# A change to a kernel

A Trainium2 kernel in Tile for eight cores. Each change is traced through the code before it is run; then its result is given, and at the end why.

## The inputs

From the reference program:

~~~python
kernel_name = 'mk_prb_d1_jaxref_r4_eceb4e'
~~~

The reference program's inputs, by name, type and shape, before any split over the cores:

~~~text
L0_attn_x: bfloat16 [4, 2048, 256]
L0_attn_Wq_down: bfloat16 [256, 1024]
L0_attn_Wk_down: bfloat16 [256, 1024]
L0_attn_Wv_down: bfloat16 [256, 1024]
L0_attn_Wq_up_c: bfloat16 [64, 8]
L0_attn_Wq_up_e: bfloat16 [64, 8]
L0_attn_Wk_up_c: bfloat16 [64, 8]
L0_attn_Wk_up_e: bfloat16 [64, 8]
L0_attn_Wv_up: bfloat16 [64, 16]
L0_attn_Wc: bfloat16 [256, 256]
L0_ffn_W_fc: bfloat16 [1024, 256]
L0_ffn_ln_w: bfloat16 [1024]
L0_ffn_ln_b: bfloat16 [1024]
L0_ffn_W_proj: bfloat16 [256, 1024]
~~~

## The kernel

This version passes the check below.

~~~python
import math
import numpy as np
import ml_dtypes
import concourse.bass as bass
from concourse import mybir
F32 = mybir.dt.float32
BF16 = mybir.dt.bfloat16
I32 = mybir.dt.int32
U16 = mybir.dt.uint16
ACTF = mybir.ActivationFunctionType
ALU = mybir.AluOpType
AX = mybir.AxisListType
ET = mybir.EngineType
from concourse.libnrt import CoreAddress, get_dma_mask_from_physical, logical_to_physical_core_id
GROUPS = [list(range(8))]
T, C, H, L, DH = 2048, 256, 16, 64, 16
HID = 1024
LN_EPS = 1e-5
CHUNKS = [(512, 512), (256, 256), (0, 256)]
SHIFT_K = 0.0783 / 16 * 0.3133
SR = 24
LAG = 3
BIG = 3.3e38
ZMAX = 1e27
WARM = 0.967
def input_shard_spec():
    return {"L0_attn_x": (("core_a", "core_b"), None, None)}
def _tables():
    inv = 1.0 / 10000.0 ** (np.arange(0, 8, 2, dtype=np.float32) / 8)
    inv8 = np.concatenate([inv, inv])
    j, e, pp = np.meshgrid(np.arange(16), np.arange(2), np.arange(64), indexing="ij")
    ktok = (128 * j + 2 * pp + e).ravel()
    fr = ktok[None, :].astype(np.float32) * inv8[:, None]
    kt = np.zeros((32, 2048), np.float32)
    kt[0:8] = 1.0
    kt[8:16] = np.cos(fr)
    kt[16:24] = np.sin(fr)
    kt[SR] = 1.0
    qts = []
    for r in range(2):
        tok = 2 * np.arange(1024) + r
        fr = tok[None, :].astype(np.float32) * inv8[:, None]
        qt = np.zeros((32, 2, 1024), np.float32)
        qt[0:8, 0] = 1.0
        qt[8:16, 0] = qt[16:24, 0] = np.cos(fr)
        qt[8:16, 1] = qt[16:24, 1] = np.sin(fr)
        qt[SR, 1] = -0.8 * np.sqrt(2.0 * np.log(tok + 1.0))
        qts.append(np.tile(qt, (4, 1, 1)))
    e, pp, m = np.meshgrid(np.arange(2), np.arange(64), np.arange(64), indexing="ij")
    masks = np.stack(
        [((pp < m) | ((pp == m) & (e <= r))).reshape(128, 64) for r in range(2)]
    ).astype(np.float32)
    m, jj, e, pp = np.meshgrid(np.arange(128), np.arange(2), np.arange(2), np.arange(64), indexing="ij")
    late = np.stack(
        [(128 * jj + 2 * pp + e > 2 * m + r).reshape(128, 256) for r in range(2)]
    ).astype(np.float32) * -1e30
    row = np.arange(128)
    same = (row[:, None] // 32) == (row[None, :] // 32)
    d = row % 32
    blk = (same & (d[:, None] < 16)).astype(np.float32)
    sel = (same & (d[:, None] < 16) & (d[None, :] == SR)).astype(np.float32) * SHIFT_K
    kone = (d == SR).astype(np.float32)[:, None]
    bf = lambda a: np.ascontiguousarray(a).astype(ml_dtypes.bfloat16)
    return dict(
        kt=bf(np.tile(kt, (4, 1))), qt=bf(np.stack(qts)), mask=bf(masks), ident=bf(np.eye(128)),
        late=bf(late), cst=np.ascontiguousarray(np.concatenate([sel, kone], 1)).astype(np.float32), blk=bf(blk),
    )
def _fills(q0, Qn):
    dia = {j: q0 + Qn - 64 * j for j in range(q0 // 64, (q0 + Qn) // 64)}
    odd = [j for j in dia if j % 2]
    even = [j for j in dia if j % 2 == 0]
    full = [(j, 0, Qn) for j in range(q0 // 64)]
    fills = []
    if Qn == 512:
        fills.append([even.pop(0)])
        fills.append([odd.pop(0)])
    for j in odd:
        room = 512 - dia[j]
        mate = next((k for k in even if dia[k] <= room), None)
        fills.append([j] if mate is None else [j, mate])
        if mate is not None:
            even.remove(mate)
    fills += [[j] for j in even]
    fills = [[(j, 64 * j - q0, dia[j]) for j in f] for f in fills]
    for f in fills:
        while full and sum(s[2] for s in f) + Qn <= 512:
            f.append(full.pop(0))
    per = 512 // Qn
    for k in range(0, len(full), per):
        fills.append(full[k : k + per])
    return fills
def kernel(tc, ins, outs):
    nc = tc.nc
    out = outs[0]
    dr = {k: nc.inline_tensor(v, name="tb_" + k) for k, v in _tables().items()}
    pid = nc.partition_id()
    r = pid % 2
    from collections import deque
    from contextlib import ExitStack
    with ExitStack() as es:
        P1 = es.enter_context(tc.sbuf_pool(name="p1", bufs=1))
        PW = es.enter_context(tc.sbuf_pool(name="pw", bufs=2))
        PS = es.enter_context(tc.psum_pool(name="ps", bufs=1))
        def sb(shape, dt, name, **kw):
            return P1.tile(shape, dt, name=name, **kw)
        flip = [0]
        def ps_S(dt=F32):
            nb_ = 3 - flip[0] % 2
            flip[0] += 1
            return PS.tile([128, nb_ * (512 if dt == F32 else 1024)], dt, name=f"S{nb_}", tag=f"S{nb_}", bufs=1)
        def ps_M(shape, dt=F32):
            return PS.tile(shape, dt, name="M", tag="M", bufs=2)
        es.enter_context(
            tc.manual_schedule(engines={ET.PE, ET.Activation, ET.DVE, ET.Pool})
        )
        dma, adma = nc.sync.dma_start, nc.scalar.dma_start
        V, A, Q = nc.vector, nc.scalar, nc.gpsimd
        ev = {}
        for c, (q0, Qn) in enumerate(CHUNKS):
            for t2 in range(0, Qn // 128, 2):
                ev[c, t2] = sb([128, 4, 2, 2, C], BF16, f"every{c}_{t2}")
        x = ins["L0_attn_x"]
        xsb = [sb([128, 4, 2, C], BF16, f"x{hf}") for hf in range(2)]
        def load_x(hf, q):
            i0 = 4 * hf + 2 * q
            src = x[0, 256 * i0 : 256 * i0 + 512, :].rearrange("(i p e) c -> p i e c", i=2, e=2)
            dma(out=xsb[hf][:, 2 * q : 2 * q + 2, :, :], in_=src)
        R1 = sb([128, 8192], BF16, "R1")
        R2 = sb([128, 8192], BF16, "R2")
        R3 = sb([128, 4160], BF16, "R3")
        wd = {
            nm: R1[:, 2048 * k : 2048 * k + 2048].rearrange("p (h l) -> p h l", h=2) for k, nm in enumerate("kqv")
        }
        xn = [
            R1[:, 6144:8192].rearrange("p (i e c) -> p i e c", i=4, e=2),
            R2[:, 0:2048].rearrange("p (i e c) -> p i e c", i=4, e=2),
        ]
        wdTv = R2[:, 2048:4096].rearrange("p (a b) -> p a b", a=8)
        tern_neg = R2[:, 4096:6144]
        lb = R2[:, 6144:7168].rearrange("p (t n) -> p t n", t=8)
        wfc = R3[:, 0:2048].rearrange("p (t d) -> p t d", t=8)
        wfcT = R3[:, 2080:4128].rearrange("p (a b) -> p a b", a=2)
        fraw = R3[:].bitcast(F32)[:, 0:2064].rearrange("p (i n) -> p i n", i=8)
        G = [R1[:, 1024 * t : 1024 * t + 1024].rearrange("p (k n) -> p k n", k=2) for t in range(8)]
        G2 = [R2[:, 1024 * t : 1024 * t + 1024].rearrange("p (k n) -> p k n", k=2) for t in range(8)]
        def load_wd(nm, a, b):
            src = ins[f"L0_attn_W{nm}_down"].rearrange("(h p) l -> p h l", p=128)
            (adma if (a, b) == (0, 1) else dma)(
                out=wd[nm][:, :, 256 * a : 256 * b], in_=src[:, :, 256 * a : 256 * b]
            )
        ident = sb([128, 128], BF16, "ident")
        u = {}
        def load_u(nm, eng):
            w = ins["L0_attn_W" + nm]
            u[nm] = sb([128, w.shape[1]], BF16, "u_" + nm)
            with nc.allow_non_contiguous_dma(reason="small up-projections"):
                for a in range(2):
                    eng(out=u[nm][64 * a : 64 * a + 64, :], in_=w[:, :])
        cst = sb([128, 129], F32, "cst")
        blk = sb([128, 128], BF16, "blk")
        pdma = nc.gpsimd.dma_start
        load_x(1, 0)
        adma(out=ident[:], in_=dr["ident"][:, :])
        load_wd("k", 0, 1)
        load_u("k_up_e", pdma)
        load_u("k_up_c", pdma)
        load_x(1, 1)
        load_wd("q", 0, 1)
        load_u("q_up_e", dma)
        load_u("q_up_c", adma)
        load_u("v_up", pdma)
        dma(out=cst[:], in_=dr["cst"][:, :])
        dma(out=blk[:], in_=dr["blk"][:, :])
        sel, kone = cst[:, 0:128], cst[:, 128:129]
        kt_tab = sb([128, 2048], BF16, "kt_tab")
        qt_tab = sb([128, 2, 1024], BF16, "qt_tab")
        dma(out=kt_tab[:, 1024:2048], in_=dr["kt"][:, 1024:2048])
        def load_qtabs(k):
            dma(
                out=qt_tab[:, :, 512 * k : 512 * k + 512],
                in_=dr["qt"][bass.ds(r, 1), :, :, 512 * k : 512 * k + 512].rearrange("o p t n -> (o p) t n"),
            )
        load_qtabs(1)
        load_x(0, 0)
        load_wd("v", 0, 4)
        mask = sb([128, 64], BF16, "mask")
        dma(out=mask[:], in_=dr["mask"][bass.ds(r, 1), :, :].rearrange("o p n -> (o p) n"))
        load_x(0, 1)
        load_wd("k", 1, 4)
        load_wd("q", 1, 4)
        dma(out=kt_tab[:, 0:1024], in_=dr["kt"][:, 0:1024])
        dma(out=wfc, in_=ins["L0_ffn_W_fc"].rearrange("(t p) d -> p t d", p=128))
        wpj = sb([128, 2, HID], BF16, "wpj")
        dma(out=wpj[:], in_=ins["L0_ffn_W_proj"].rearrange("(t p) h -> p t h", p=128))
        load_qtabs(0)
        lnw = sb([128, 8], BF16, "lnw")
        lnb = sb([128, 8], BF16, "lnb")
        with nc.allow_non_contiguous_dma(reason="small vectors"):
            dma(out=lnw[:], in_=ins["L0_ffn_ln_w"].rearrange("(t p) -> p t", p=128))
            dma(out=lnb[:], in_=ins["L0_ffn_ln_b"].rearrange("(t p) -> p t", p=128))
        wc = sb([128, 2, C], BF16, "wc")
        dma(out=wc[:], in_=ins["L0_attn_Wc"].rearrange("(h p) c -> p h c", p=128))
        ones = sb([128, 128], BF16, "ones")
        ones_f = sb([128, 128], F32, "ones_f")
        warm = sb([128, 1], F32, "warm")
        mhalf = sb([128, 4], F32, "mhalf")
        Q.memset(mhalf[:], -0.5)
        dummy = sb([128, 512], BF16, "dummy")
        Q.memset(ones[:], 1.0)
        Q.memset(dummy[:], 0.0)
        Q.memset(warm[:], 0.0)
        A.activation(warm[:], warm[:], ACTF.Exp)
        ubk = sb([128, 2, 32], BF16, "ubk")
        ubq = sb([128, 2, 2, 32], BF16, "ubq")
        ubv = sb([128, 2, 16], BF16, "ubv")
        Q.memset(ubk[:], 0.0)
        Q.memset(ubq[:], 0.0)
        Q.memset(ubv[:], 0.0)
        vaug = sb([128, 16, H, 17], BF16, "vaug")
        def rot(eng, dst, src):
            s_ = src.rearrange("p (m t) -> p m t", t=2)
            d_ = dst.rearrange("p (m t) -> p m t", t=2)
            eng.tensor_scalar(out=d_[:, :, 0], in0=s_[:, :, 1], scalar1=-1.0, scalar2=None, op0=ALU.mult)
            eng.tensor_copy(out=d_[:, :, 1], in_=s_[:, :, 0])
        def build_ubk(eng):
            for a in range(2):
                pr = slice(64 * a, 64 * a + 64)
                eng.tensor_copy(out=ubk[pr, a, 0:8], in_=u["k_up_c"][pr, :])
                eng.tensor_copy(out=ubk[pr, a, 8:16], in_=u["k_up_e"][pr, :])
                rot(eng, ubk[pr, a, 16:24], u["k_up_e"][pr, :])
        def build_ubq(eng):
            for a in range(2):
                pr = slice(64 * a, 64 * a + 64)
                eng.tensor_copy(out=ubq[pr, 0, a, 0:8], in_=u["q_up_c"][pr, :])
                for o in (8, 16):
                    eng.tensor_copy(out=ubq[pr, 0, a, o : o + 8], in_=u["q_up_e"][pr, :])
                    rot(eng, ubq[pr, 1, a, o : o + 8], u["q_up_e"][pr, :])
        xnT = [sb([128, 2, 512], BF16, f"xnT{k}") for k in range(4)]
        xqT = [sb([128, 2, 512], BF16, f"xqT{hf}") for hf in range(2)]
        st = sb([128, 16, 6], F32, "st")
        mv = sb([128, 16, 2], F32, "mv")
        rs = sb([128, 16], F32, "rs")
        nb = sb([128, 16], F32, "nb")
        def ln_stats(hf, q, mid=None):
            for i in (2 * q, 2 * q + 1):
                for e in range(2):
                    k = 8 * hf + 2 * i + e
                    V.bn_stats(out=st[:, k, :], in_=xsb[hf][:, i, e, :])
                if mid is not None:
                    mid()
                    mid = None
                for e in range(2):
                    k = 8 * hf + 2 * i + e
                    V.bn_aggr(out=mv[:, k, :], in_=st[:, k, :])
            sl = slice(8 * hf + 4 * q, 8 * hf + 4 * q + 4)
            Q.tensor_scalar(out=rs[:, sl], in0=mv[:, sl, 1], scalar1=LN_EPS, scalar2=None, op0=ALU.add)
            Q.tensor_tensor(out=rs[:, sl], in0=rs[:, sl], in1=mhalf[:], op=ALU.pow)
        def ln_bias(hf, q):
            sl = slice(8 * hf + 4 * q, 8 * hf + 4 * q + 4)
            V.scalar_tensor_tensor(
                out=nb[:, sl], in0=mv[:, sl, 0], scalar=-1.0, in1=rs[:, sl], op0=ALU.mult, op1=ALU.mult
            )
        def ln_apply(hf, q, on_act):
            for i in (2 * q, 2 * q + 1):
                for e in range(2):
                    k = 8 * hf + 2 * i + e
                    if on_act:
                        A.activation(
                            xn[hf][:, i, e, :], xsb[hf][:, i, e, :], ACTF.Identity,
                            bias=nb[:, k : k + 1], scale=rs[:, k : k + 1],
                        )
                    else:
                        V.tensor_scalar(
                            out=xn[hf][:, i, e, :], in0=xsb[hf][:, i, e, :],
                            scalar1=mv[:, k, 0:1], scalar2=rs[:, k : k + 1], op0=ALU.subtract, op1=ALU.mult,
                        )
        vcopy = lambda o, i: V.tensor_copy(out=o, in_=i)
        acopy = lambda o, i: A.copy(out=o, in_=i)
        def x_transposes(k, ps, evict):
            hf, q = k // 2, k % 2
            for ch in range(2):
                for i in range(2):
                    for e in range(2):
                        o = ps[ch][:, 256 * i : 256 * i + 256].rearrange("c (j e p) -> c j e p", j=2, e=2)[:, :, e, :]
                        nc.tensor.transpose(o, xn[hf][:, 2 * q + i, e, 128 * ch : 128 * ch + 128], ident[:])
            for ch in range(2):
                evict[ch](xnT[k][:, ch, :], ps[ch])
        def xq_copy(k):
            hf, q = k // 2, k % 2
            for ch in range(2):
                v = xnT[k][:, ch, :].rearrange("c (j e p) -> c j e p", j=4, e=2)
                V.tensor_copy(
                    out=xqT[hf][:, ch, 256 * q : 256 * q + 256].rearrange("c (j p) -> c j p", j=4),
                    in_=v[:, :, bass.ds(r, 1), :].rearrange("c j o p -> c j (o p)"),
                )
        weffk = sb([128, 4, 2, 128], BF16, "weffk")
        weffq = sb([128, 4, 2, 2, 128], BF16, "weffq")
        wveff = sb([128, 2, C], BF16, "wveff")
        selk = sb([128, 4, 128], BF16, "selk")
        def fold_T(g, ps, copy):
            t = [PW.tile([128, 2, 256], BF16, name=f"wdT{nm}") for nm in "kq"]
            for n_, nm in enumerate("kq"):
                for a in range(2):
                    for ch in range(2):
                        o = 256 * a + 128 * ch
                        nc.tensor.transpose(
                            ps[n_][:, o : o + 128],
                            wd[nm][:, ch, 256 * g + 128 * a : 256 * g + 128 * a + 128], ident[:],
                        )
                copy[n_](t[n_][:].rearrange("p a c -> p (a c)"), ps[n_])
            return t
        def fold_k(g, t, ps, copy):
            for ch in range(2):
                for a in range(2):
                    nc.tensor.matmul(
                        ps[:, 128 * ch + 64 * a : 128 * ch + 64 * a + 64],
                        lhsT=t[0][:, a, 128 * ch : 128 * ch + 128],
                        rhs=ubk[:].rearrange("p a d -> p (a d)"), start=True, stop=True,
                    )
            copy(weffk[:, g, :, :].rearrange("p h d -> p (h d)"), ps[:, 0:256])
        def fold_q(g, t, ps, copy):
            for ch in range(2):
                for a in range(2):
                    nc.tensor.matmul(
                        ps[:, 256 * ch : 256 * ch + 256].rearrange("p (t d) -> p t d", t=2)[:, :, 64 * a : 64 * a + 64],
                        lhsT=t[1][:, a, 128 * ch : 128 * ch + 128],
                        rhs=ubq[:].rearrange("p t a d -> p t (a d)"), start=True, stop=True,
                    )
            copy(weffq[:, g, :, :, :].rearrange("p h t d -> p (h t d)"), ps[:, 0:512])
        def shift_tasks(g):
            s_ = {}
            def a():
                ab = PW.tile([128, 256], BF16, name="wabs", bufs=1)
                V.tensor_single_scalar(
                    ab[:].bitcast(U16), weffk[:, g, :, :].rearrange("p h d -> p (h d)").bitcast(U16), 0x7FFF,
                    op=ALU.bitwise_and,
                )
                s_["ab"] = ab
            def b():
                ps = ps_M([128, 512])
                for ch in range(2):
                    nc.tensor.matmul(
                        ps[:, 0:1], lhsT=s_["ab"][:, 128 * ch : 128 * ch + 128], rhs=ones[:, 0:1],
                        start=(ch == 0), stop=(ch == 1),
                    )
                s_["a1"] = PW.tile([128, 1], BF16, name="a1")
                V.tensor_copy(out=s_["a1"][:], in_=ps[:, 0:1])
            def c():
                ps = ps_M([128, 512])
                nc.tensor.matmul(ps[:, 0:1], lhsT=blk[:], rhs=s_["a1"][:], start=True, stop=True)
                a2 = PW.tile([128, 1], F32, name="a2")
                V.tensor_copy(out=a2[:], in_=ps[:, 0:1])
                V.tensor_scalar(out=selk[:, g, :], in0=sel, scalar1=a2[:], scalar2=None, op0=ALU.mult)
            return [a, b, c]
        def fold_v_T(half, copy):
            ps = ps_M([128, 1024], BF16)
            for a in range(4):
                lt = 4 * half + a
                for ch in range(2):
                    nc.tensor.transpose(
                        ps[:, 256 * a + 128 * ch : 256 * a + 128 * ch + 128],
                        wd["v"][:, ch, 128 * lt : 128 * lt + 128], ident[:],
                    )
            copy(wdTv[:, 4 * half : 4 * half + 4, :].rearrange("p a b -> p (a b)"), ps[:])
        def fold_v(copy):
            ps = ps_M([128, 512])
            for ch in range(2):
                for lt in range(8):
                    nc.tensor.matmul(
                        ps[:, 256 * ch + 32 * lt : 256 * ch + 32 * lt + 32],
                        lhsT=wdTv[:, lt, 128 * ch : 128 * ch + 128], rhs=ubv[:].rearrange("p a d -> p (a d)"),
                        start=True, stop=True,
                    )
            copy(wveff[:].rearrange("p h c -> p (h c)"), ps[:])
        ready = set()
        KT = [[sb([128, 512], BF16, f"KT{g}_{k}") for k in range(4)] for g in range(4)]
        QT = [[sb([128, 512], BF16, f"QT{g}_{k}") for k in range(2)] for g in range(4)]
        def k_task(g, k, ps=None):
            def f():
                p_ = ps_M([128, 512])[:] if ps is None else ps
                for ch in range(2):
                    nc.tensor.matmul(
                        p_, lhsT=weffk[:, g, ch, :], rhs=xnT[k][:, ch, :], start=(ch == 0), stop=(ch == 1)
                    )
                V.scalar_tensor_tensor(
                    out=KT[g][k][:], in0=p_, scalar=kone, in1=kt_tab[:, 512 * k : 512 * k + 512],
                    op0=ALU.add, op1=ALU.mult,
                )
                ready.add(("k", g, k))
            return f
        def q_tasks(g, k, ps=None, act=False, mid=None):
            s_ = {}
            tab = qt_tab[:, :, 512 * k : 512 * k + 512]
            def a():
                p_ = ps_M([128, 512])[:] if ps is None else ps[0]
                for ch in range(2):
                    nc.tensor.matmul(
                        p_, lhsT=weffq[:, g, ch, 0, :], rhs=xqT[k][:, ch, :], start=(ch == 0), stop=(ch == 1)
                    )
                s_["ab"] = PW.tile([128, 512], BF16, name="qab")
                s_["t1"] = PW.tile([128, 512], BF16, name="qt1")
                if act:
                    A.activation(s_["ab"][:], p_, ACTF.Abs)
                    V.tensor_tensor(out=s_["t1"][:], in0=p_, in1=tab[:, 0, :], op=ALU.mult)
                else:
                    qp = PW.tile([128, 512], BF16, name="qp", bufs=1)
                    V.tensor_copy(out=qp[:], in_=p_)
                    V.tensor_single_scalar(s_["ab"][:].bitcast(U16), qp[:].bitcast(U16), 0x7FFF, op=ALU.bitwise_and)
                    V.tensor_tensor(out=s_["t1"][:], in0=qp[:], in1=tab[:, 0, :], op=ALU.mult)
            def b():
                p_ = ps_M([128, 512])[:] if ps is None else ps[1]
                for ch in range(2):
                    nc.tensor.matmul(
                        p_, lhsT=weffq[:, g, ch, 1, :], rhs=xqT[k][:, ch, :], start=(ch == 0), stop=False
                    )
                if mid is not None:
                    mid()
                nc.tensor.matmul(p_, lhsT=selk[:, g, :], rhs=s_["ab"][:], start=False, stop=True)
                t2 = PW.tile([128, 512], BF16, name="qt2", bufs=1)
                V.tensor_tensor(out=t2[:], in0=p_, in1=tab[:, 1, :], op=ALU.mult)
                V.tensor_tensor(out=QT[g][k][:], in0=s_["t1"][:], in1=t2[:], op=ALU.add)
                ready.add(("q", g, k))
            return [a, b]
        def v_task(j0, act=False):
            def f():
                ps = ps_M([128, 512])
                cp = acopy if act else vcopy
                for a in range(2):
                    j = j0 + a
                    for ch in range(2):
                        nc.tensor.matmul(
                            ps[:, 256 * a : 256 * a + 256],
                            lhsT=xnT[j // 4][:, ch, 128 * (j % 4) : 128 * (j % 4) + 128],
                            rhs=wveff[:, ch, :], start=(ch == 0), stop=(ch == 1),
                        )
                cp(vaug[:, j0 : j0 + 2, :, 0:16], ps[:].rearrange("p (j h d) -> p j h d", j=2, d=16))
                ready.update({("v", j0), ("v", j0 + 1)})
            return f
        wpP = sb([128, 8, 257], BF16, "wpP")
        bw = sb([128, C], F32, "bw")
        cs = sb([128, C], F32, "cs")
        base = sb([128, 8, C], F32, "xb")
        def ternary_tasks(w, nm):
            s_ = sb([128, 4], F32, "abs_" + nm)
            th = sb([128, 2], F32, "th_" + nm)
            sl = [slice(512 * k, 512 * k + 512) for k in range(4)]
            def red(k):
                return lambda: V.tensor_reduce(
                    out=s_[:, k : k + 1], in_=w[:, sl[k]], axis=AX.X, op=ALU.add, apply_absolute_value=True
                )
            def thr():
                ps = ps_M([128, 512])
                V.tensor_reduce(out=th[:, 0:1], in_=s_[:], axis=AX.X, op=ALU.add)
                nc.tensor.matmul(ps[:, 0:1], lhsT=ones_f[:], rhs=th[:, 0:1], start=True, stop=True)
                V.tensor_scalar(
                    out=th[:, 0:1], in0=ps[:, 0:1], scalar1=0.5 / (HID * C), scalar2=0.5e-6, op0=ALU.mult, op1=ALU.add
                )
                V.tensor_scalar(out=th[:, 1:2], in0=th[:, 0:1], scalar1=-1.0, scalar2=None, op0=ALU.mult)
            def quant(k):
                def f():
                    V.tensor_scalar(
                        out=tern_neg[:, sl[k]], in0=w[:, sl[k]], scalar1=th[:, 1:2], scalar2=None, op0=ALU.is_lt
                    )
                    V.scalar_tensor_tensor(
                        out=w[:, sl[k]], in0=w[:, sl[k]], scalar=th[:, 0:1], in1=tern_neg[:, sl[k]],
                        op0=ALU.is_gt, op1=ALU.subtract,
                    )
                return f
            return [red(k) for k in range(4)] + [thr] + [quant(k) for k in range(4)]
        def fc_T(ch):
            def f():
                ps = ps_M([128, 1024], BF16)
                for t in range(8):
                    nc.tensor.transpose(
                        ps[:, 128 * t : 128 * t + 128], wfc[:, t, 128 * ch : 128 * ch + 128], ident[:]
                    )
                V.tensor_copy(out=wfcT[:, ch, :], in_=ps[:])
            return f
        def pj_T(t0):
            def f():
                ps = ps_M([128, 1024], BF16)
                for a in range(4):
                    for dc in range(2):
                        nc.tensor.transpose(
                            ps[:, 256 * a + 128 * dc : 256 * a + 128 * dc + 128],
                            wpj[:, dc, 128 * (t0 + a) : 128 * (t0 + a) + 128], ident[:],
                        )
                V.tensor_copy(
                    out=wpP[:, t0 : t0 + 4, 0:256], in_=ps[:].rearrange("p (a b) -> p a b", a=4)
                )
            return f
        def pj_bias_a():
            for t in range(8):
                V.tensor_scalar(
                    out=lb[:, t, :], in0=ones[:], scalar1=lnb[:, t : t + 1], scalar2=None, op0=ALU.mult
                )
        def pj_bias_b():
            ps = ps_M([128, 512])
            for t in range(8):
                nc.tensor.matmul(ps[:, 0:256], lhsT=lb[:, t, :], rhs=wpP[:, t, 0:256], start=(t == 0), stop=(t == 7))
            V.tensor_copy(out=bw[:], in_=ps[:, 0:256])
        def pj_bias_c(hf):
            def f():
                for i in range(4 * hf, 4 * hf + 4):
                    V.tensor_tensor(
                        out=base[:, i, :],
                        in0=xsb[i // 4][:, i % 4, bass.ds(r, 1), :].rearrange("p o c -> p (o c)"),
                        in1=bw[:], op=ALU.add,
                    )
            return f
        def pj_scale():
            for t in range(8):
                V.tensor_scalar(
                    out=wpP[:, t, 0:256], in0=wpP[:, t, 0:256], scalar1=lnw[:, t : t + 1], scalar2=None, op0=ALU.mult
                )
            Q.memset(wpP[:, :, 256:257], 1.0)
        def pj_sum():
            ps = ps_M([128, 512])
            for t in range(8):
                nc.tensor.matmul(ps[:, 0:256], lhsT=ones[:], rhs=wpP[:, t, 0:256], start=(t == 0), stop=(t == 7))
            V.tensor_copy(out=cs[:], in_=ps[:, 0:256])
        def gelu_step(units):
            ps = ps_S()
            for b, (t, k) in enumerate(units):
                for ch in range(2):
                    nc.tensor.matmul(
                        ps[:, 512 * b : 512 * b + 512], lhsT=wfcT[:, ch, 128 * t : 128 * t + 128],
                        rhs=xqT[k][:, ch, :], start=(ch == 0), stop=(ch == 1),
                    )
            n = len(units)
            t0, k0 = units[0]
            o = 1024 * t0 + 512 * k0
            A.activation(R1[:, o : o + 512 * n], ps[:, 0 : 512 * n], ACTF.Gelu)
        def square(u0):
            def f():
                o = 512 * u0
                Q.tensor_tensor(out=R2[:, o : o + 512], in0=R1[:, o : o + 512], in1=R1[:, o : o + 512], op=ALU.mult)
            return f
        def ffn_out(i):
            def f():
                ps = ps_M([128, 512])
                k, o = i // 4, 128 * (i % 4)
                for t in range(8):
                    nc.tensor.matmul(
                        ps[:, 0:257], lhsT=G[t][:, k, o : o + 128], rhs=wpP[:, t, :],
                        start=(t == 0), stop=(t == 7), skip_group_check=True,
                    )
                for t in range(8):
                    nc.tensor.matmul(
                        ps[:, 257:258], lhsT=G2[t][:, k, o : o + 128], rhs=ones[:, 0:1],
                        start=(t == 0), stop=(t == 7), skip_group_check=True,
                    )
                V.tensor_copy(out=fraw[:, i, :], in_=ps[:, 0:258])
            return f
        def ffn_stats(k):
            sl = slice(4 * k, 4 * k + 4)
            mu, var, y, mr = (sb([128, 4], F32, f"f_{n_}{k}") for n_ in ("mu", "var", "rs", "mr"))
            def f():
                V.tensor_scalar(out=mu[:], in0=fraw[:, sl, 256], scalar1=1.0 / HID, scalar2=None, op0=ALU.mult)
                V.tensor_tensor(out=var[:], in0=mu[:], in1=mu[:], op=ALU.mult)
                V.scalar_tensor_tensor(
                    out=var[:], in0=fraw[:, sl, 257], scalar=1.0 / HID, in1=var[:], op0=ALU.mult, op1=ALU.subtract
                )
                V.tensor_scalar(out=var[:], in0=var[:], scalar1=0.0, scalar2=LN_EPS, op0=ALU.max, op1=ALU.add)
                Q.tensor_tensor(out=y[:], in0=var[:], in1=mhalf[:], op=ALU.pow)
            def fin():
                V.scalar_tensor_tensor(
                    out=mr[:], in0=mu[:], scalar=-1.0, in1=y[:], op0=ALU.mult, op1=ALU.mult
                )
                for i in range(4):
                    b_ = base[:, 4 * k + i, :]
                    V.scalar_tensor_tensor(
                        out=b_, in0=fraw[:, 4 * k + i, 0:256], scalar=y[:, i : i + 1], in1=b_, op0=ALU.mult, op1=ALU.add
                    )
                    V.scalar_tensor_tensor(
                        out=b_, in0=cs[:], scalar=mr[:, i : i + 1], in1=b_, op0=ALU.mult, op1=ALU.add
                    )
                ready.add(("base", k))
            return [f, fin]
        def all_fills():
            return deque(
                (c, g, h, f) for c, ch in enumerate(CHUNKS) for g in range(4) for f in _fills(*ch) for h in range(4)
            )
        acc = PS.tile([128, 512], F32, name="acc", tag="A", bufs=1)
        av, done = {}, {}
        total = {c: len(_fills(*CHUNKS[c])) * 4 for c in range(len(CHUNKS))}
        def scores(step):
            ps = ps_S()
            for b, (c, g, h, segs) in enumerate(step):
                o = 512 * b
                for j, qo, w in segs:
                    q = CHUNKS[c][0] + qo
                    assert ("k", g, j // 4) in ready and ("q", g, q // 512) in ready, (c, g, h, j)
                    nc.tensor.matmul(
                        ps[:, o : o + w],
                        lhsT=KT[g][j // 4][32 * h : 32 * h + 32, 128 * (j % 4) : 128 * (j % 4) + 128],
                        rhs=QT[g][q // 512][32 * h : 32 * h + 32, q % 512 : q % 512 + w],
                        start=True, stop=True,
                    )
                    o += w
            return ps
        pbuf = [sb([128, 3 - k % 2, 576], BF16, f"P{k}") for k in range(6)]
        for p_ in pbuf:
            Q.memset(p_[:, :, 0:64], 0.0)
        def exps(step, ps):
            p = next(q_ for q_ in pbuf if q_.shape[1] >= len(step))
            pbuf.remove(p)
            pbuf.append(p)
            widths = [sum(s_[2] for s_ in f[3]) for f in step]
            b = 0
            while b < len(step):
                e = b
                while e < len(step) and widths[e] == widths[b]:
                    e += 1
                src = ps[:].rearrange("p (b n) -> p b n", n=512)[:, b:e, 0 : widths[b]]
                A.activation(p[:, b:e, 64 : 64 + widths[b]], src, ACTF.Exp, scale=0.25)
                b = e
            return p
        def masks(step, p, fast):
            eng = Q if step[-1][0] == 0 else V
            where = []
            for b, (c, g, h, segs) in enumerate(step):
                o = 64
                offs = []
                for j, qo, w in segs:
                    if 64 * j >= CHUNKS[c][0]:
                        offs.append(o)
                    o += w
                where.append(offs)
            b = 0
            while b < len(step):
                e = b + 1
                while e < len(step) and where[e] == where[b]:
                    e += 1
                for o in where[b]:
                    t = p[:, b:e, o : o + 64]
                    mk = mask[:].unsqueeze(1).broadcast_to([128, e - b, 64])
                    if fast:
                        eng.tensor_tensor(out=t, in0=t, in1=mk, op=ALU.mult)
                    else:
                        V.scalar_tensor_tensor(out=t, in0=t, scalar=BIG, in1=mk, op0=ALU.min, op1=ALU.mult)
                b = e
        def avs(step, p):
            for b, (c, g, h, segs) in enumerate(step):
                nt = CHUNKS[c][1] // 128
                if (c, g) not in av:
                    av[c, g] = acc[:, 0 : 68 * nt].rearrange("p (t h d) -> p t h d", t=nt, h=4)
                    done[c, g] = 0
                o = 64
                for k, (j, qo, w) in enumerate(segs):
                    assert ("v", j) in ready, (c, g, h, j)
                    back = qo % 128
                    assert back == 0 or k == 0
                    for a in range(qo - back, qo + w, 128):
                        first = done[c, g] == 0 and k == 0 and a == qo - back
                        nc.tensor.matmul(
                            av[c, g][:, a // 128, h, :],
                            lhsT=p[:, b, o + a - qo : o + a - qo + 128], rhs=vaug[:, j, 4 * g + h, :],
                            start=first, stop=False, skip_group_check=True,
                        )
                    o += w
                done[c, g] += 1
                if done[c, g] == total[c]:
                    finish_group(c, g)
        yb = {}
        def finish_group(c, g):
            nt = CHUNKS[c][1] // 128
            a = av[c, g]
            if c not in yb:
                yb[c] = sb([128, nt, 4, 4, 16], BF16, f"y{c}")
            rr = PW.tile([128, nt, 4], F32, name=f"rr{nt}")
            V.reciprocal(out=rr[:], in_=a[:, :, :, 16])
            zo = CHUNKS[c][0] // 8 + 4 * nt * g
            zz = zall[:, zo : zo + 4 * nt].rearrange("p (t h) -> p t h", h=4)
            V.tensor_tensor(
                out=yb[c][:, :, g, :, :], in0=a[:, :, :, 0:16],
                in1=rr[:].unsqueeze(3).broadcast_to([128, nt, 4, 16]), op=ALU.mult,
            )
            if g == 3:
                for t2 in range(0, nt, 2):
                    late_tasks.extend(out_tasks(c, t2))
            V.scalar_tensor_tensor(out=zz, in0=a[:, :, :, 16], scalar=1e-3, in1=rr[:], op0=ALU.mult, op1=ALU.add)
        late_tasks = deque()
        zall = sb([128, 128], F32, "zall")
        def out_tasks(c, t2):
            q0, Qn = CHUNKS[c]
            yT = sb([128, 2, 2, 128], BF16, f"yT{c}_{t2}", tag="yT", bufs=2)
            osb = sb([128, 2, C], BF16, f"osb{c}_{t2}", tag="osb", bufs=2)
            def a():
                ps = ps_M([128, 1024], BF16)
                for t in range(2):
                    for hf in range(2):
                        nc.tensor.transpose(
                            ps[:, 256 * t + 128 * hf : 256 * t + 128 * hf + 128],
                            yb[c][:, t2 + t, 2 * hf : 2 * hf + 2, :, :].rearrange("p g h d -> p (g h d)"), ident[:],
                        )
                V.tensor_copy(out=yT[:].rearrange("p a b n -> p (a b n)"), in_=ps[:, 0:512])
            def b():
                assert ("base", q0 // 512) in ready
                ps = ps_M([128, 512])
                for t in range(2):
                    for hf in range(2):
                        nc.tensor.matmul(
                            ps[:, 256 * t : 256 * t + 256], lhsT=yT[:, t, hf, :], rhs=wc[:, hf, :],
                            start=(hf == 0), stop=(hf == 1),
                        )
                i = q0 // 128 + t2
                V.tensor_tensor(
                    out=osb[:].rearrange("p a b -> p (a b)"), in0=ps[:],
                    in1=base[:, i : i + 2, :].rearrange("p a b -> p (a b)"), op=ALU.add,
                )
                send(c, t2, osb)
            return [a, b]
        allflags = sb([1, 8, 8], I32, "allflags")
        cc = None
        sems = {}
        def open_exchange(stack, extra, n):
            nonlocal cc
            cc = stack.enter_context(
                tc.collective(replica_groups=GROUPS, shared_outs=[e[:] for e in ev.values()] + extra, sems=len(ev) + n)
            )
            sems.clear()
            sems.update(zip([*ev, "flag"], cc.sems))
        cstack = es.enter_context(ExitStack())
        open_exchange(cstack, [allflags[:]], 1)
        def send(c, t2, osb):
            e, recv = ev[c, t2], sems[c, t2]
            for arm in tc.SwitchCoreId([ET.Pool, ET.SP] + ([ET.Activation] if c == 2 else []), n=128):
                me = arm.logical % 8
                node = arm.logical - me
                phys = [logical_to_physical_core_id(node + k, arm.node_id_4) for k in range(8)]
                to = CoreAddress.from_physical(phys[0])
                dmask = [get_dma_mask_from_physical(p_, phys[0]) for p_ in phys]
                for t in range(2):
                    cc.remote_dma(
                        e[:, me // 2, t, me % 2, :], osb[:, t, :], remote_sem=recv,
                        pid=to.pnc, routing_id=to.rid, dma_engine_mask=dmask[me],
                    )
                if me == 0:
                    cc.wait_inc(recv, 2 * sum(bin(m).count("1") for m in dmask), acquire=[e[:]])
                    i = CHUNKS[c][0] // 128 + t2
                    for b in range(4):
                        dst = out[b, 256 * i : 256 * i + 512, :].rearrange("(t p r) c -> p t (r c)", t=2, r=2)
                        src = e[:, b, :, :, :].rearrange("p t r c -> p t (r c)")
                        (adma if c == 2 and b % 2 else dma)(out=dst, in_=src)
        def idle(n):
            for _ in range(n):
                nc.tensor.matmul(acc[:], lhsT=ones[:], rhs=dummy[:], start=True, stop=True)
        idle(6)
        ln_stats(1, 0)
        build_ubk(V)
        ln_stats(1, 1, mid=lambda: ln_bias(1, 0))
        t0 = fold_T(0, [ps_M([128, 1024], BF16)[:, 0:512] for _ in range(2)], [acopy, acopy])
        idle(4)
        build_ubq(V)
        ln_apply(1, 0, True)
        for a in range(2):
            pr = slice(64 * a, 64 * a + 64)
            Q.tensor_copy(out=ubv[pr, a, :], in_=u["v_up"][pr, :])
        Q.memset(vaug[:, :, :, 16:17], 1.0)
        Q.memset(ones_f[:], 1.0)
        ln_apply(1, 1, False)
        fold_k(0, t0, ps_M([128, 512])[:], acopy)
        fold_q(0, t0, ps_M([128, 512])[:], acopy)
        sa, sb_, sc = shift_tasks(0)
        pa, pb = ps_S(BF16), ps_S(BF16)
        idle(2)
        x_transposes(2, [pa[:, 0:512], pb[:, 0:512]], [vcopy, vcopy])
        idle(1)
        x_transposes(3, [ps_M([128, 1024], BF16)[:, 0:512] for _ in range(2)], [acopy, vcopy])
        xq_copy(2)
        sa()
        sb_()
        xq_copy(3)
        sc()
        pa, pb = ps_S(), ps_S()
        k_task(0, 2)()
        idle(1)
        qa, qb = q_tasks(0, 1, [pa[:, 0:512], pb[:, 0:512]], act=True)
        qa()
        qb()
        fold_v_T(0, acopy)
        fold_v_T(1, acopy)
        ln_stats(0, 0)
        fold_v(acopy)
        ln_stats(0, 1)
        idle(3)
        def x0(k):
            def f():
                ps = [ps_M([128, 1024], BF16)[:, 0:512] for _ in range(2)]
                x_transposes(k, ps, [vcopy, vcopy])
                xq_copy(k)
            return f
        def fold_tasks(g):
            s_ = {}
            def a():
                s_["t"] = fold_T(g, [ps_M([128, 1024], BF16)[:, 0:512] for _ in range(2)], [vcopy, vcopy])
            return [
                (1024, a),
                (256, lambda: fold_k(g, s_["t"], ps_M([128, 512])[:], vcopy)),
                (512, lambda: fold_q(g, s_["t"], ps_M([128, 512])[:], vcopy)),
            ] + [(200, f) for f in shift_tasks(g)]
        def mix(*lists):
            out_ = []
            for k in range(max(map(len, lists))):
                out_ += [l[k] for l in lists if k < len(l)]
            return out_
        def z(*fs):
            return [(200, f) for f in fs]
        def kt(g, k):
            return (1024, k_task(g, k), ("k", g, k))
        def vt(j):
            return (1024, v_task(j), ("v", j))
        def qt(g, k):
            a, b = q_tasks(g, k)
            return [(1024, a), (1536, b, ("q", g, k))]
        fill = deque()
        fill += mix([vt(8), vt(10), kt(0, 3), vt(14), vt(12)], z(lambda: ln_apply(0, 0, False), lambda: ln_apply(0, 1, False)))
        f1, f2, f3 = fold_tasks(1), fold_tasks(2), fold_tasks(3)
        fill += [(1024, x0(0)), f1[0], kt(0, 0)] + [vt(0), f1[1], vt(2), f1[2], f1[3]]
        fill += [f1[4], (1024, x0(1)), f1[5], kt(1, 2), kt(0, 1), vt(4), kt(1, 3), vt(6), kt(1, 0)]
        def group_tasks(g):
            a, b = qt(g, 1)
            return [a, kt(g, 2), b, kt(g, 3), kt(g, 0), kt(g, 1)]
        t1 = z(*ternary_tasks(R3[:, 0:2048], "fc"))
        t2 = z(*ternary_tasks(wpj[:].rearrange("p a b -> p (a b)"), "pj"))
        fill += mix(qt(1, 1), [kt(1, 1)])
        fill += mix(f2, t1[:5]) + mix(group_tasks(2), t1[5:]) + [(1024, fc_T(0)), (1024, fc_T(1))]
        fill += mix(t2[:5], f3) + t2[5:]
        n_before_gelu = len(fill)
        g3 = group_tasks(3)
        pj = [(1024, pj_T(0)), (1024, pj_T(4)), (200, pj_bias_a), (2048, pj_bias_b), (200, pj_bias_c(1)), (200, pj_bias_c(0)), (200, pj_scale), (2048, pj_sum)]
        fill += mix(z(*[square(k) for k in range(16)]), g3 + pj)
        s1, s0 = ffn_stats(1), ffn_stats(0)
        fill += mix([(2064, ffn_out(i)) for i in (4, 5, 6, 7)], qt(0, 0)) + [(200, s1[0]), (200, s1[1], "base1")]
        fill += mix([(2064, ffn_out(i)) for i in (0, 1, 2, 3)], qt(1, 0) + qt(2, 0)) + qt(3, 0) + [(200, s0[0]), (200, s0[1], "base0")]
        todo = all_fills()
        due = {}
        n = at = 0
        lst = list(todo)
        while at < len(lst):
            w = 3 - (flip[0] + n) % 2
            for c, g, h, f in lst[at : at + w]:
                for j, qo, wd_ in f:
                    due.setdefault(("k", g, j // 4), n)
                    due.setdefault(("q", g, (CHUNKS[c][0] + qo) // 512), n)
                    due.setdefault(("v", j - j % 2), n + LAG)
            at += w
            n += 1
        due["gelu"] = 42
        due["base1"] = due["q", 0, 0] + 2
        due["base0"] = n - 4
        plan = []
        cum = 0
        for pos, it in enumerate(fill):
            cum += it[0]
            tag = it[2] if len(it) > 2 else None
            if pos == n_before_gelu - 1:
                tag = "gelu"
            if tag is not None:
                plan.append((cum, due[tag], tag))
        print("fill cols", cum, "steps", n)
        pend = deque()
        popped = 0
        gelu_done = False
        cols = 0
        def pop():
            nonlocal popped, cols
            if late_tasks:
                late_tasks.popleft()()
                return
            if fill and (popped < n_before_gelu or gelu_done):
                it = fill.popleft()
                it[1]()
                popped += 1
                cols += it[0]
        def quota(n):
            want = 0.0
            for cum_, d, tag in plan:
                if cum_ > cols:
                    want = max(want, (cum_ - cols) / max(d - 2 - n, 1))
            return cols + want
        def attention(fast):
            nonlocal gelu_done
            pend = deque()
            n = 0
            while todo:
                if not gelu_done and popped >= n_before_gelu:
                    units = [(t, k) for t in range(8) for k in range(2)]
                    while units:
                        k = 3 - flip[0] % 2
                        gelu_step(units[:k])
                        units = units[k:]
                    gelu_done = True
                    print("gelu at", n)
                stp = [todo.popleft() for _ in range(min(len(todo), 3 - flip[0] % 2))]
                while True:
                    need = {("k", g, j // 4) for c, g, h, f in stp for j, qo, w in f}
                    need |= {("q", g, (CHUNKS[c][0] + f[0][1]) // 512) for c, g, h, f in stp}
                    if need <= ready:
                        break
                    print("forced", n, need - ready)
                    pop()
                ps = scores(stp)
                p = exps(stp, ps)
                pend.append((stp, p))
                goal = quota(n) if fast else 0
                slots = 1
                if cols < goal or late_tasks:
                    pop()
                if len(pend) > LAG:
                    nxt = pend.popleft()
                    while not {("v", j) for c, g, h, f in nxt[0] for j, qo, w in f} <= ready:
                        print("forced v", n)
                        pop()
                    avs(*nxt)
                while cols < goal - 150 and slots < 5:
                    pop()
                    slots += 1
                if len(pend) > 1:
                    masks(*pend[-2], fast)
                n += 1
            masks(*pend[-1], fast)
            print("left", len(fill), "gelu", gelu_done, "steps", n)
            while fill:
                fill.popleft()[1]()
            while pend:
                avs(*pend.popleft())
        attention(True)
        okz = sb([128, 128], BF16, "okz")
        ok = sb([128, 1], BF16, "ok")
        bad = sb([1, 8], I32, "bad")
        anybad = sb([1, 1], I32, "anybad")
        while len(late_tasks) > 1:
            late_tasks.popleft()()
        V.tensor_scalar(out=okz[:], in0=zall[:], scalar1=ZMAX, scalar2=None, op0=ALU.is_lt)
        V.tensor_reduce(out=ok[:], in_=okz[:], axis=AX.X, op=ALU.min)
        psf = ps_M([128, 512])
        nc.tensor.matmul(psf[0:1, 0:8], lhsT=ok[:], rhs=ones[:, 0:8], start=True, stop=True)
        V.tensor_scalar(out=bad[:], in0=psf[0:1, 0:8], scalar1=127.5, scalar2=None, op0=ALU.is_lt)
        while late_tasks:
            late_tasks.popleft()()
        inc = cc.remote_dma_broadcast_einops(allflags[:], bad[:], remote_sem=sems["flag"], repeat="R p f -> S p R f")
        cc.wait_inc(sems["flag"], inc, acquire=[allflags[:]])
        V.tensor_reduce(out=anybad[:], in_=allflags[:].rearrange("p a b -> p (a b)"), axis=AX.X, op=ALU.max)
        cstack.close()
        again = nc.values_load(anybad[:], min_val=0, max_val=1)
        def true_max():
            late = sb([128, 256], BF16, "late")
            dma(out=late[:], in_=dr["late"][bass.ds(r, 1), :, :].rearrange("o p n -> (o p) n"))
            keep = sb([128, 1], F32, "keep")
            V.tensor_scalar(out=keep[:], in0=kone, scalar1=-1.0, scalar2=1.0, op0=ALU.mult, op1=ALU.add)
            neg = sb([128, 128], BF16, "neg")
            V.memset(neg[:], 0.0)
            for g in range(4):
                for i in range(8):
                    for h in range(4):
                        mx = PW.tile([128, 4], F32, name="mx")
                        rows = slice(32 * h, 32 * h + SR)
                        for kk in range(i // 2 + 1):
                            last = kk == i // 2
                            w = 256 * (i % 2 + 1) if last else 512
                            ps = ps_M([128, 512])
                            nc.tensor.matmul(
                                ps[:, 0:w], lhsT=QT[g][i // 4][rows, 128 * (i % 4) : 128 * (i % 4) + 128],
                                rhs=KT[g][kk][rows, 0:w], start=True, stop=True,
                            )
                            if last:
                                V.tensor_tensor(out=ps[:, w - 256 : w], in0=ps[:, w - 256 : w], in1=late[:], op=ALU.add)
                            V.tensor_reduce(out=mx[:, kk : kk + 1], in_=ps[:, 0:w], axis=AX.X, op=ALU.max)
                        m1 = PW.tile([128, 1], F32, name="m1")
                        V.tensor_reduce(out=m1[:], in_=mx[:, 0 : i // 2 + 1], axis=AX.X, op=ALU.max)
                        V.tensor_scalar(
                            out=neg[:, 32 * h + SR : 32 * h + SR + 1], in0=m1[:], scalar1=-1.0, scalar2=None, op0=ALU.mult
                        )
                    ps = ps_M([128, 1024], BF16)
                    nc.tensor.transpose(ps[:, 0:128], neg[:], ident[:])
                    q = QT[g][i // 4][:, 128 * (i % 4) : 128 * (i % 4) + 128]
                    V.scalar_tensor_tensor(out=q, in0=q, scalar=keep[:], in1=ps[:, 0:128], op0=ALU.mult, op1=ALU.add)
        with tc.If(again != 0):
            with ExitStack() as again_stack:
                open_exchange(again_stack, [], 0)
                true_max()
                av.clear()
                todo.extend(all_fills())
                attention(False)
                while late_tasks:
                    late_tasks.popleft()()
~~~

## The check

Each version is built for the chip and then run in the instruction-level simulator with its race detector on. The run must end, and the outputs must be finite and agree with the reference within bounds. A version can fail by a data race, a semaphore race, a deadlock, NaN or inf, wrong values, a read of memory that it has not written, or a refusal by the build. The simulator fills memory that was never written with NaN and refuses most reads of bytes that still belong to an earlier tile. Tile gives a tile its slot at its first write; tiles of one tag take their slots in the order in which the code first writes them, while other ready work may be reordered; a deadlock over slots is found when the kernel is built.

## Change 1, to the kernel above

~~~diff
--- before.py
+++ after.py
@@ -17,7 +17,7 @@
 HID = 1024
 LN_EPS = 1e-5
 CHUNKS = [(512, 512), (256, 256), (0, 256)]
-SHIFT_K = 0.0783 / 16 * 0.3133
+SHIFT_K = 0.0783 / 16 * 0.3133 * 8
 SR = 24
 LAG = 3
 BIG = 3.3e38
@@ -44,7 +44,7 @@
         qt[0:8, 0] = 1.0
         qt[8:16, 0] = qt[16:24, 0] = np.cos(fr)
         qt[8:16, 1] = qt[16:24, 1] = np.sin(fr)
-        qt[SR, 1] = -0.8 * np.sqrt(2.0 * np.log(tok + 1.0))
+        qt[SR, 1] = -1.05 * np.sqrt(2.0 * np.log(tok + 2.0))
         qts.append(np.tile(qt, (4, 1, 1)))
     e, pp, m = np.meshgrid(np.arange(2), np.arange(64), np.arange(64), indexing="ij")
     masks = np.stack(
@@ -669,7 +669,9 @@
             if c not in yb:
                 yb[c] = sb([128, nt, 4, 4, 16], BF16, f"y{c}")
             rr = PW.tile([128, nt, 4], F32, name=f"rr{nt}")
-            V.reciprocal(out=rr[:], in_=a[:, :, :, 16])
+            lm = PW.tile([128, nt, 4], F32, name=f"lm{nt}")
+            V.tensor_scalar(out=lm[:], in0=a[:, :, :, 16], scalar1=1e-36, scalar2=None, op0=ALU.max)
+            V.reciprocal(out=rr[:], in_=lm[:])
             zo = CHUNKS[c][0] // 8 + 4 * nt * g
             zz = zall[:, zo : zo + 4 * nt].rearrange("p (t h) -> p t h", h=4)
             V.tensor_tensor(
@@ -679,7 +681,7 @@
             if g == 3:
                 for t2 in range(0, nt, 2):
                     late_tasks.extend(out_tasks(c, t2))
-            V.scalar_tensor_tensor(out=zz, in0=a[:, :, :, 16], scalar=1e-3, in1=rr[:], op0=ALU.mult, op1=ALU.add)
+            V.scalar_tensor_tensor(out=zz, in0=lm[:], scalar=1e-3, in1=rr[:], op0=ALU.mult, op1=ALU.add)
         late_tasks = deque()
         zall = sb([128, 128], F32, "zall")
         def out_tasks(c, t2):
~~~

### Trace

1. Hunks in order.
 - `SHIFT_K` grows by 8. It enters `sel`, hence `cst[:, 0:128]`, `selk` and row SR of `QT`.
 - `qt[SR, 1]` becomes `-1.05*sqrt(2 ln(tok+2))`; this is the same inline table, with the same shape and dtype.
 - `finish_group` gains `lm`, tag `lm4` or `lm2` in PW. The reciprocal now reads `lm`, not PSUM.
 - `zz` reads `lm` instead of `a[:, :, :, 16]`.

2. What is row SR for? `weffk` has zeros in column SR, so `in0=p_, scalar=kone` gives (0+1)*1 = 1 for every key. The Q row is SHIFT_K * sum|q| * sum|weffk| * table. Every key of a query therefore gets the same addend, even after bf16 rounding, because K's row is exactly 1. Softmax cancels it: numerator `a[..., 0:16]` and denominator column 16 scale alike. A wrong shift alone cannot bias finite, representable results.

3. How large is it? With 4096 weights of deviation sigma, sum|weffk| is about 3277 sigma. A k element deviates by 16 sigma, which is 0.0783/16 times that sum. The norm of q is about 0.3133 times sum|q|. So the old SHIFT_K gives one deviation of the score. The new shift is 8.4*sqrt(2 ln(tok+2)) deviations: about 9.9 at token 0, and at token 2047 about 8.4*3.9 = 32.8, against 3.1 before. Overflow of `ACTF.Exp` becomes less likely, underflow more so.

4. Does underflow give wrong values? Write s for the deviation after `scale=0.25`. At s = 1 the last rows have Z near 2048*1.6*e^-33, about 1.6e-11, which fp32 and bf16 hold. At s = 2 it is still about 1e-24. Above that, Z can fall to 1e-27 and below. The scale of the drawn weights is not printed, so both cases are followed.

5. Underflow with the clamp: Z = 0 gives `lm` = 1e-36, `rr` = 1e36 and product 0*1e36 = 0, finite. `zz` = 1e-39 + 1e36, so `is_lt` against `ZMAX` 1e27 yields 0. Then `ok` = 0, the column sum is at most 127, `bad` = 1, and the broadcast makes `anybad` = 1 on all cores. The clamp does not hide the row: every Z under 1e-27 still trips it. Rows with Z above it have accurate ratios: bf16's smallest normal is near 1e-38, and terms lost there are negligible next to Z. The old reciprocal of 0 would have produced inf and 0*inf; this version avoids that.

6. Does the second pass undo the shift? `true_max` uses `rows = slice(32*h, 32*h+SR)`, 24 rows, so SR is excluded. `keep` is 0 at SR, and `q*keep + neg^T` replaces the huge value by minus the true maximum. 0 times a finite shift is 0, and bf16 holds the shift. Z is then near 1 or more, and `lm` equals Z. The maximum for token `2m+r` covers only keys up to it, through `late`; later keys in the diagonal are handled by `min BIG` and the mask.

7. State for the second pass: `av.clear()` restarts `first`, with `done` reset on the new key. `yb[c]` is kept and rewritten. `base` is only read by output tasks, so it is not added twice. `pbuf` columns 0:64 keep their zeros. `fill` is empty, `gelu_done` is true and `ready` is full. `open_exchange` replaces `sems` before `send`, after `cstack.close()` ended the first collective. The internals of the collective lie outside the printed lines.

8. `lm` operands: VectorE takes one PSUM input and writes F32 to SBUF; the Trainium skill's PSUM page allows that read. The later `scalar_tensor_tensor` has both inputs in SBUF starting at partition 0, so no quadrant mismatch arises. `lm` is fully written before `V.reciprocal` reads it, a dependency Tile orders; the skill warns that DRAIN alone does not.

9. Slots: `lm4` and `lm2` with two buffers each add about 192 bytes. `lm` has its last reader, `zz`, in the same call, so rotation at the third group waits on earlier VectorE work only. `acc` loses its `zz` read, and its final reader is the `yb` multiply; the next group's first matmul depends on that. No cycle forms.

10. Weighing: the shift cancels when Z survives and is detected and replaced when it does not. The riskiest new access is `rr` built from the clamped `lm`, closed by 1e36 exceeding `ZMAX`. The remaining risk is a heavily used retry branch under the race detector. The forecast is a pass.

Verdict before the run: it passes the check (chance of passing: 73 in 100).

### Result

The version passed the check.

## Why change 1 passed

A near version produced NaN or inf:

~~~text
concourse.bass_interp.WorkerFailure: Worker process crashed during simulation: 1 (exit code 1), 2 (exit code 1), 3 (exit code 1), 4 (exit code 1), 5 (exit code 1), 6 (exit code 1), 7 (exit code 1), 8 (exit code 1)
Worker 1 raised bass_rust.NonfiniteError: rr4_1051 has 32768 nonfinite elements, 100%
(The other workers' errors are in this exception's `raised`, and on stderr.)
~~~

From that version to this one:

~~~diff
--- before.py
+++ after.py
@@ -45,5 +45,5 @@
         qt[8:16, 0] = qt[16:24, 0] = np.cos(fr)
         qt[8:16, 1] = qt[16:24, 1] = np.sin(fr)
-        qt[SR, 1] = -0.8 * np.sqrt(2.0 * np.log(tok + 1.0))
+        qt[SR, 1] = -1.05 * np.sqrt(2.0 * np.log(tok + 2.0))
         qts.append(np.tile(qt, (4, 1, 1)))
     e, pp, m = np.meshgrid(np.arange(2), np.arange(64), np.arange(64), indexing="ij")
@@ -670,5 +670,7 @@
                 yb[c] = sb([128, nt, 4, 4, 16], BF16, f"y{c}")
             rr = PW.tile([128, nt, 4], F32, name=f"rr{nt}")
-            V.reciprocal(out=rr[:], in_=a[:, :, :, 16])
+            lm = PW.tile([128, nt, 4], F32, name=f"lm{nt}")
+            V.tensor_scalar(out=lm[:], in0=a[:, :, :, 16], scalar1=1e-36, scalar2=None, op0=ALU.max)
+            V.reciprocal(out=rr[:], in_=lm[:])
             zo = CHUNKS[c][0] // 8 + 4 * nt * g
             zz = zall[:, zo : zo + 4 * nt].rearrange("p (t h) -> p t h", h=4)
@@ -680,5 +682,5 @@
                 for t2 in range(0, nt, 2):
                     late_tasks.extend(out_tasks(c, t2))
-            V.scalar_tensor_tensor(out=zz, in0=a[:, :, :, 16], scalar=1e-3, in1=rr[:], op0=ALU.mult, op1=ALU.add)
+            V.scalar_tensor_tensor(out=zz, in0=lm[:], scalar=1e-3, in1=rr[:], op0=ALU.mult, op1=ALU.add)
         late_tasks = deque()
         zall = sb([128, 128], F32, "zall")
~~~

The softmax cancels row SR only while the denominator survives in fp32, and with `SHIFT_K` eight times larger it need not.

The near version shows this: `rr4_1051 has 32768 nonfinite elements, 100%`. A tile `[128, 4, 4]` read through `broadcast_to([128, nt, 4, 16])` gives 128·4·4·16 = 32768, so the message likely names the `yb` multiply. Every denominator of that 512-query group was then zero, or too small to invert, at `V.reciprocal(out=rr[:], in_=a[:, :, :, 16])`.

The table edit is no cure: -1.05 and `tok + 2.0` push the shift further down, so those denominators vanish again. What differs in the right direction is `scalar1=1e-36 ... op0=ALU.max`: `rr` is at most about 1e36, and 0·1e36 is 0.

The clamp does not hide the loss. `zall` receives about 1e36, above `ZMAX` = 1e27, so `ok` is 0, `bad` is 1 and all cores enter `tc.If(again != 0)`. There `true_max` leaves out row SR (`32 * h + SR`), zeroes the estimate through `keep` and writes minus the true maximum, so correct outputs replace the first pass's. That the retry ran is inferred from the near message; no printed output shows it. The deciding rule, a finite floor whose reciprocal exceeds the alarm, comes from the code. Not run on a chip.

The trace in hindsight. The forecast was right. Steps 5 and 6 decided it: clamp, alarm at 1e27, then replacement of row SR. Recounts agree: 8·1.05 = 8.4; 8.4·sqrt(2 ln 2) is about 9.9; 8.4·sqrt(2 ln 2049) is about 32.8; `lm4` and `lm2` with two buffers are 2·(64 + 32) = 192 bytes. Step 4 left the weight scale open because the drawn inputs are not printed; the near message settles it for one `rr4` group, which underflows wholly, so the surviving cases at s = 1 and s = 2 are not those inputs. The pass also settles step 10's doubt about the retry branch in the simulator. Step 7 rested on the collective's unprinted internals. The trace named no fault, and the run showed none.

To carry over. When a change enlarges an estimated softmax shift, follow a denominator of exactly zero: check that a floor keeps its reciprocal finite, that the floored value still trips the alarm, and that the fallback discards the estimate.
